# A change to a kernel

A Trainium2 kernel in Tile for eight cores. Each change is traced through the code before it is run; then its result is given, and at the end why.

## The inputs

From the reference program:

~~~python
kernel_name = 'mk_conv_preact_d2_conv_nchw128_r2_985831'
~~~

The reference program's inputs, by name, type and shape, before any split over the cores:

~~~text
x: bfloat16 [16, 64, 64, 64]
L0_conv_w_in: bfloat16 [128, 64]
L0_conv_b_in: bfloat16 [128]
L0_conv_kg_w1: bfloat16 [128, 128]
L0_conv_kg_b1: bfloat16 [128]
L0_conv_kg_w2: bfloat16 [1152, 128]
L0_conv_kg_b2: bfloat16 [1152]
L0_conv_w_out: bfloat16 [64, 128]
L0_conv_b_out: bfloat16 [64]
L1_conv_w_off: bfloat16 [18, 64, 3, 3]
L1_conv_b_off: bfloat16 [18]
L1_conv_w_mask: bfloat16 [9, 64, 3, 3]
L1_conv_b_mask: bfloat16 [9]
L1_conv_w_def: bfloat16 [64, 64, 3, 3]
L1_conv_w_1x1: bfloat16 [64, 91, 1, 1]
L1_conv_b_1x1: bfloat16 [64]
L1_conv_bn_gamma: bfloat16 [64]
L1_conv_bn_beta: bfloat16 [64]
L1_conv_bn_mean: bfloat16 [64]
L1_conv_bn_var: bfloat16 [64]
~~~

## The kernel

This version passes the check below.

~~~python
import contextlib
import numpy as np
import ml_dtypes
import concourse.bass as bass
import concourse.tile as tile
from concourse import mybir
BF = mybir.dt.bfloat16
F32 = mybir.dt.float32
U16 = mybir.dt.uint16
ACT = mybir.ActivationFunctionType
OP = mybir.AluOpType
RNG = 5
MAGIC = 12582912.0
PX = 4096
RING = 6
def input_shard_spec():
    return {"x": (("core_a", "core_b", "hbm"), None, None, None)}
def _first_group(a, ti):
    return (2 * a + ti - 1 - RNG) // 6
def _groups(a, ti):
    lo, hi = 2 * a + ti - 1 - RNG, 2 * a + ti + RNG
    g0 = _first_group(a, ti)
    return [(n, g0 + n) for n in range(3) if 0 <= g0 + n <= 10 and 6 * (g0 + n) <= hi and 6 * (g0 + n) + 5 >= lo]
def _last_group(qd):
    qd = min(qd, 7)
    return max(g for i in range(4) for ti in range(3) for _, g in _groups(4 * qd + i, ti))
def _consts():
    p = np.arange(128)
    bf = ml_dtypes.bfloat16
    ident = np.eye(128)
    sa = np.zeros((32, 128))
    sb = np.zeros((32, 128))
    for lane in range(128):
        b, r, q = lane // 64, lane // 32 % 2, lane % 32
        base = 12 * b + 6 * r
        for hl in range(2):
            sa[base + hl, lane] = 2.0 * (1 + q)
            sb[base + hl, lane] = 2.0 * (1 - q)
            w = 2 if q else 4
            sa[base + w + hl, lane] = -2.0
            sb[base + w + hl, lane] = 2.0
    sa = np.tile(sa, (4, 1))
    sb = np.tile(sb, (4, 1))
    wpk = np.zeros((128, 32))
    for i in range(128):
        wpk[i, (127 - i) // 4] = 16.0 ** ((127 - i) % 4)
    perm = np.zeros((128, 27))
    for t in range(9):
        perm[2 * t, t] = 0.5
        perm[2 * t + 1, 9 + t] = 1.0
        perm[18 + t, 18 + t] = 1.0
    cor = np.zeros((128, 256))
    for t in range(9):
        oob = np.zeros((64, 64))
        for y in range(64):
            for x in range(64):
                oob[y, x] = not (0 <= y + t // 3 - 1 < 64 and 0 <= x + t % 3 - 1 < 64)
        c = np.zeros(256)
        cc = oob[:, [0, 63]].copy()
        cc[0] = 0
        cc[63] = 0
        c[0:128] = -cc.reshape(-1)
        c[128:192] = -oob[0]
        c[192:256] = -oob[63]
        cor[t] = cor[64 + t] = c
    cb = np.concatenate([ident, sa, sb, wpk, perm, cor], axis=1).astype(bf)
    pair = np.where((p[:, None] // 2) == (p[None, :] // 2), 0.5, 0.0)
    a = np.arange(32)
    k = np.arange(9)
    yb = (2 * a[None, :, None] + (p[:, None, None] >= 64) + (k // 3)[None, None, :] - 1) * 0.5 - 0.5
    xb = (p[:, None] % 64) + (k % 3)[None, :] - 1.0
    pg = np.zeros((128, 1))
    for c in range(108):
        pg[c] = 8 * 4369.0 * (c // 6 % 2)
    cf = np.concatenate([pair, yb.reshape(128, -1), xb, pg], axis=1).astype(np.float32)
    cn = np.zeros((3, 32, 9))
    for n in range(3):
        for aa in range(32):
            for kk in range(9):
                cn[n, aa, kk] = 3 * (_first_group(aa, kk // 3) + n) - 1
    cn = np.broadcast_to(cn.reshape(1, -1), (128, 864)).astype(bf)
    return cb, cf, np.ascontiguousarray(cn)
def kernel(tc, ins, outs):
    _body(tc, ins, outs, False)
def _body(tc, ins, outs, solo):
    nc = tc.nc
    pe, dve, act, pool, sp = nc.tensor, nc.vector, nc.scalar, nc.gpsimd, nc.sync
    cb_np, cf_np, cn_np = _consts()
    cb_d = nc.inline_tensor(cb_np, name="c_bf")
    cf_d = nc.inline_tensor(cf_np, name="c_f32")
    cn_d = nc.inline_tensor(cn_np, name="c_cn")
    far_d = nc.dram_tensor("far_tags_scratch", [8, 2, 108, 128], U16)
    tags_d = nc.dram_tensor("tags_scratch", [8, 2, 108, 128], U16)
    pid = None if solo else {e.engine: e.partition_id() for e in (pool, sp)}
    of = outs[0][:, :, :, :].rearrange("b c h w -> (b c) (h w)")
    gat = None if solo else [nc.dram_tensor(f"gathered{q}", [128, 8, 512], BF) for q in range(8)]
    es = contextlib.ExitStack()
    with tc.manual_schedule(engines={mybir.EngineType.PE, mybir.EngineType.Activation, mybir.EngineType.DVE}), es:
        cst = es.enter_context(tc.sbuf_pool(name="cst", bufs=1))
        X1 = cst.tile([128, PX], F32, name="X1")
        G1S = cst.tile([128, 66, 64], BF, name="G1S")
        CB = cst.tile([128, cb_np.shape[1]], BF, name="CB")
        CF = cst.tile([128, cf_np.shape[1]], F32, name="CF")
        CN = cst.tile([128, 3, 288], BF, name="CN")
        ident = CB[:, 0:128]
        SA = CB[:, 128:256]
        SB = CB[:, 256:384]
        WPK = CB[:, 384:416]
        PERM = CB[0:27, 416:443]
        COR = CB[:, 443:699]
        PAIR = CF[:, 0:128]
        YB = CF[:, 128:416].rearrange("p (a k) -> p a k", a=32)
        XB = CF[:, 416:425]
        PG = CF[0:108, 425:426]
        ONE = cst.tile([128, 1], F32, name="ONE")
        NRNG = cst.tile([128, 1], F32, name="NRNG")
        warm_act = cst.tile([128, 1], F32, name="warm_act")
        WD = cst.tile([128, 2, 576], BF, name="WD")
        WOM = cst.tile([128, 64], BF, name="WOM")
        W27 = cst.tile([128, 9, 54], BF, name="W27")
        B54 = cst.tile([128, 54], F32, name="B54")
        EB = cst.tile([128, 32, 2, 64], BF, name="EB")
        OFF = cst.tile([128, 32, 2, 27], F32, name="OFF")
        M = cst.tile([128, 32, 9, 2], F32, name="M")
        TG = [[cst.tile([128, 27, 4, 32], U16, name=f"TG{b}_{s}") for s in range(2)] for b in range(2)]
        RTs = [cst.tile([128, 8, 3, 128], BF, name=f"RT{s}") for s in range(2)]
        ZB = [cst.tile([128, 2, 4, 576], BF, name=f"Z{s}") for s in range(RING)]
        G02 = [ZB[RING - 2 + e][:].rearrange("p b s f -> p (b s f)")[:, 0:4224].rearrange("p (h w) -> p h w", w=64) for e in range(2)]
        with tc.sbuf_pool(name="s1", bufs=1) as s1:
            ps1_cm = tc.psum_pool(name="ps1", bufs=2)
            ps1 = ps1_cm.__enter__()
            def stp(shape, dt, nm):
                return ps1.tile(shape, dt, name=nm, tag="setup")
            X = s1.tile([128, PX], BF, name="X")
            xf = ins["x"][:, :, :, :].rearrange("b c h w -> (b c) (h w)")
            for i in range(4):
                (sp if i % 2 == 0 else act).dma_start(out=X[:, i * 1024:(i + 1) * 1024], in_=xf[:, i * 1024:(i + 1) * 1024])
            sp.dma_start(out=CB[:], in_=cb_d[:, :])
            WI = s1.tile([128, 2, 64], BF, name="WI")
            act.dma_start(out=WI[:, 0, :], in_=ins["L0_conv_w_in"][:, :])
            act.dma_start(out=WI[:, 1, :], in_=ins["L0_conv_w_in"][:, :])
            KW1 = s1.tile([128, 128], BF, name="KW1")
            sp.dma_start(out=KW1[:], in_=ins["L0_conv_kg_w1"][:, :])
            KW2 = s1.tile([128, 9, 128], BF, name="KW2")
            act.dma_start(out=KW2[:], in_=ins["L0_conv_kg_w2"][:, :].rearrange("(c t) h -> c t h", t=9))
            sp.dma_start(out=CF[:], in_=cf_d[:, :])
            cols_b = s1.tile([128, 4], BF, name="cols_b")
            cols = s1.tile([128, 4], F32, name="cols")
            sp.dma_start(out=cols_b[:, 0:1], in_=ins["L0_conv_b_in"][:].unsqueeze(1))
            act.dma_start(out=cols_b[:, 1:2], in_=ins["L0_conv_kg_b1"][:].unsqueeze(1))
            for b in range(2):
                pool.dma_start(out=cols_b[64 * b:64 * b + 64, 2:3], in_=ins["L0_conv_b_out"][:].unsqueeze(1))
            B2 = s1.tile([1, 1152], BF, name="B2")
            sp.dma_start(out=B2[:], in_=ins["L0_conv_kg_b2"][:].unsqueeze(0))
            binr = s1.tile([128, 128], BF, name="binr")
            act.dma_start(out=binr[:], in_=ins["L0_conv_b_in"][:].partition_broadcast(128))
            WOT0 = s1.tile([64, 128], BF, name="WOT0")
            pool.dma_start(out=WOT0[:], in_=ins["L0_conv_w_out"][:, :])
            W27r = s1.tile([27, 576], BF, name="W27r")
            pool.dma_start(out=W27r[0:18, :], in_=ins["L1_conv_w_off"][:, :, :, :].rearrange("k c i j -> k (c i j)"))
            pool.dma_start(out=W27r[18:27, :], in_=ins["L1_conv_w_mask"][:, :, :, :].rearrange("k c i j -> k (c i j)"))
            b27c = s1.tile([27, 1], BF, name="b27c")
            pool.dma_start(out=b27c[0:18, :], in_=ins["L1_conv_b_off"][:].unsqueeze(1))
            pool.dma_start(out=b27c[18:27, :], in_=ins["L1_conv_b_mask"][:].unsqueeze(1))
            W1 = s1.tile([64, 91], BF, name="W1")
            pool.dma_start(out=W1[:], in_=ins["L1_conv_w_1x1"][:, :, :, :].rearrange("o i a b -> o (i a b)"))
            WDF = s1.tile([64, 576], BF, name="WDF")
            pool.dma_start(out=WDF[:], in_=ins["L1_conv_w_def"][:, :, :, :].rearrange("o c i j -> o (c i j)"))
            bnb = s1.tile([64, 5], BF, name="bnb")
            for i, nm in enumerate(["gamma", "beta", "mean", "var"]):
                pool.dma_start(out=bnb[:, i:i + 1], in_=ins["L1_conv_bn_" + nm][:].unsqueeze(1))
            pool.dma_start(out=bnb[:, 4:5], in_=ins["L1_conv_b_1x1"][:].unsqueeze(1))
            pool.dma_start(out=CN[:], in_=cn_d[:, :].rearrange("p (n a) -> p n a", n=3))
            ones = s1.tile([1, 128], BF, name="ones")
            ones9 = s1.tile([128, 1], BF, name="ones9")
            nhalf = s1.tile([128, 1], F32, name="nhalf")
            XP = s1.tile([128, 66, 66], BF, name="XP")
            W1s = s1.tile([64, 192], BF, name="W1s")
            mxn = s1.tile([128, 2], F32, name="mxn")
            dve.memset(nhalf[:], -0.5)
            dve.memset(ONE[:], 1.0)
            dve.memset(NRNG[:], -RNG / 2)
            dve.memset(ones[:], 1.0)
            dve.memset(ones9[:], 1.0)
            dve.memset(mxn[:], 0.0)
            for e in (0, 65):
                dve.memset(XP[:, e, :], 0.0)
                dve.memset(XP[:, :, e:e + 1], 0.0)
                dve.memset(G1S[:, e, :], 0.0)
                for g in G02:
                    dve.memset(g[:, e, :], 0.0)
            dve.memset(G02[0][:, :, 0:1], 0.0)
            dve.memset(G02[1][:, :, 63:64], 0.0)
            pool.memset(W27[:], 0.0)
            pool.memset(W1s[:], 0.0)
            for b in range(2):
                pool.memset(WD[64 * (1 - b):64 * (1 - b) + 64, b, :], 0.0)
            def warm(n):
                wt = ps1.tile([128, 256], F32, name="warm", tag="wo")
                for _ in range(n):
                    pe.matmul(wt[:], lhsT=ident, rhs=CB[:, 0:256], start=True, stop=True)
            def gn_stats(st, nm):
                mv = s1.tile([128, 2], F32, name=nm + "mv")
                dve.bn_aggr(mv[:], st[:].rearrange("p a b -> p (a b)"))
                dve.scalar_tensor_tensor(mv[:, 1:2], mv[:, 0:1], mv[:, 0:1], mv[:, 1:2], op0=OP.mult, op1=OP.add)
                pp = stp([128, 2], F32, nm + "pp")
                pe.matmul(pp[:], lhsT=PAIR, rhs=mv[:], start=True, stop=True)
                warm(25 if nm == "g1" else 20)
                gm = s1.tile([128, 4], F32, name=nm + "gm")
                dve.tensor_copy(gm[:, 0:2], pp[:])
                dve.scalar_tensor_tensor(gm[:, 2:3], gm[:, 0:1], gm[:, 0:1], gm[:, 1:2], op0=OP.mult, op1=OP.subtract)
                dve.tensor_scalar(gm[:, 2:3], gm[:, 2:3], -1.0, 0.0, op0=OP.mult, op1=OP.max)
                dve.tensor_scalar(gm[:, 2:3], gm[:, 2:3], 1e-5, None, op0=OP.add)
                pool.tensor_tensor(gm[:, 2:3], gm[:, 2:3], nhalf[:], op=OP.pow)
                dve.scalar_tensor_tensor(gm[:, 3:4], gm[:, 0:1], -1.0, gm[:, 2:3], op0=OP.mult, op1=OP.mult)
                return mv, gm
            st1 = s1.tile([128, 8, 6], F32, name="st1")
            for i in range(8):
                dve.bn_stats(st1[:, i, :], X[:, 512 * i:512 * i + 512])
            warm(7)
            w_inT = s1.tile([128, 128], F32, name="w_inT")
            t0 = stp([128, 128], BF, "t0")
            pe.transpose(t0[:], WI[:].rearrange("p a b -> p (a b)"), ident)
            act.copy(w_inT[:], t0[:])
            w1T = s1.tile([128, 128], F32, name="w1T")
            t1 = stp([128, 128], BF, "t1")
            pe.transpose(t1[:], KW1[:], ident)
            act.copy(w1T[:], t1[:])
            w2T = s1.tile([128, 9, 128], BF, name="w2T")
            for h in range(2):
                n = 5 - h
                t3 = stp([128, n, 128], BF, "t3")
                for i in range(n):
                    pe.transpose(t3[:, i, :], KW2[:, 5 * h + i, :], ident)
                act.copy(w2T[:, 5 * h:5 * h + n, :], t3[:])
            warm(4)
            w_outT = s1.tile([128, 64], BF, name="w_outT")
            t2 = stp([128, 64], BF, "t2")
            pe.transpose(t2[:], WOT0[:], ident[0:64, 0:64])
            act.copy(w_outT[:], t2[:])
            pool.tensor_copy(cols[:, 0:3], cols_b[:, 0:3])
            bo2 = cols[:, 2:3]
            mv1, gm1 = gn_stats(st1, "g1")
            for b in range(2):
                h = slice(64 * b, 64 * b + 64)
                dve.tensor_scalar(mxn[h, b:b + 1], mv1[h, 0:1], gm1[h, 2:3], gm1[h, 3:4], op0=OP.mult, op1=OP.add)
            for i in range(4):
                dst = XP[:, 1 + 16 * i:17 + 16 * i, 1:65]
                src = X[:, 1024 * i:1024 * i + 1024].rearrange("p (h w) -> p h w", w=64)
                act.activation(dst, src, ACT.Identity, scale=gm1[:, 2:3], bias=gm1[:, 3:4])
            pl = stp([128, 2], F32, "pl")
            pe.matmul(pl[:], lhsT=w_inT[:], rhs=mxn[:], start=True, stop=True)
            pooled = s1.tile([128, 2], F32, name="pooled")
            dve.tensor_scalar(pooled[:], pl[:], cols[:, 0:1], None, op0=OP.add)
            warm(5)
            hp = stp([128, 2], F32, "hp")
            pe.matmul(hp[:], lhsT=w1T[:], rhs=pooled[:], start=True, stop=True)
            hc = s1.tile([128, 2], F32, name="hc")
            dve.tensor_scalar(hc[:], hp[:], cols[:, 1:2], 0.0, op0=OP.add, op1=OP.max)
            warm(6)
            HB = s1.tile([128, 2, 2, 64], BF, name="HB")
            hcb = hc[:].unsqueeze(2).to_broadcast([128, 2, 64])
            dve.tensor_copy(HB[:, 0], hcb)
            dve.tensor_tensor(HB[:, 1], hcb, HB[:, 0], op=OP.subtract)
            Mt = s1.tile([128, 9, 128], BF, name="Mt")
            KBr = s1.tile([128, 9, 128], BF, name="KBr")
            KB = s1.tile([128, 128], BF, name="KB")
            b2v = B2[:].rearrange("p (c t) -> p t c", t=9)
            kps = []
            for i in range(3):
                kp = ps1.tile([128, 3, 128], F32, name="kp", tag=f"y{i % 2}")
                for hl in range(2):
                    pe.matmul(kp[:], lhsT=HB[:, hl].rearrange("p b c -> p (b c)"), rhs=w2T[:, 3 * i:3 * i + 3, :], start=hl == 0, stop=False)
                pe.matmul(kp[:], lhsT=ones[:], rhs=b2v[:, 3 * i:3 * i + 3, :], start=False, stop=True)
                dve.tensor_tensor(Mt[:, 3 * i:3 * i + 3, :], kp[:], w_inT[:].unsqueeze(1).to_broadcast([128, 3, 128]), op=OP.mult)
                kps.append(kp)
            for i in range(3):
                dve.tensor_tensor(KBr[:, 3 * i:3 * i + 3, :], kps[i][:], binr[:].unsqueeze(1).to_broadcast([128, 3, 128]), op=OP.mult)
            for b in range(2):
                sp.dma_start(out=KB[64 * b:64 * b + 9, :], in_=KBr[64 * b:64 * b + 1, :, :])
            mb = s1.tile([128, 2], F32, name="mb")
            st2 = s1.tile([128, 8, 6], F32, name="st2")
            ysl = {}
            def conv(ch):
                ys = [ps1.tile([128, 8, 64], F32, name=f"y{b}", tag=f"y{b}") for b in range(2)]
                for t in range(9):
                    ti, tj = divmod(t, 3)
                    for b in range(2):
                        pe.matmul(ys[b][:], lhsT=Mt[64 * b:64 * b + 64, t, :],
                                  rhs=XP[64 * b:64 * b + 64, 8 * ch + ti:8 * ch + ti + 8, tj:tj + 64], start=t == 0, stop=False)
                if ch == 0:
                    for b in range(2):
                        mp = stp([128, 1], F32, "mp")
                        pe.matmul(mp[:], lhsT=KB[64 * b:64 * b + 9, :], rhs=ones9[64 * b:64 * b + 9, :], start=True, stop=True)
                        dve.tensor_copy(mb[:, b:b + 1], mp[:])
                for b in range(2):
                    kb, rows = KB[64 * b:64 * b + 9, :], slice(64 * b, 64 * b + 9)
                    for e in range(2):
                        if ch == 7 * e:
                            pe.matmul(ys[b][:, 7 * e, :], lhsT=kb, rhs=COR[rows, 128 + 64 * e:192 + 64 * e], start=False, stop=False)
                    pe.matmul(ys[b][:, :, 0:64:63], lhsT=kb, rhs=COR[rows, 16 * ch:16 * ch + 16], start=False, stop=True)
                hms = []
                for b in range(2):
                    hm = s1.tile([128, 512], BF, name="hm", bufs=4)
                    act.activation(hm[:], ys[b][:].rearrange("p a c -> p (a c)"), ACT.Mish, bias=mb[:, b:b + 1])
                    hms.append(hm)
                ysl[ch] = hms
            def proj(ch):
                op_ = ps1.tile([128, 512], F32, name="wo", tag="wo")
                for b in range(2):
                    pe.matmul(op_[64 * b:64 * b + 64, :], lhsT=w_outT[:], rhs=ysl[ch][b][:], start=True, stop=True)
                xs = X1[:, 512 * ch:512 * ch + 512]
                dve.scalar_tensor_tensor(xs, op_[:], bo2, X[:, 512 * ch:512 * ch + 512], op0=OP.add, op1=OP.add)
                dve.bn_stats(st2[:, ch, :], xs)
            bn = s1.tile([64, 8], F32, name="bn")
            W1aT = s1.tile([64, 64], BF, name="W1aT")
            bcol = s1.tile([64, 128], BF, name="bcol")
            ebs = s1.tile([128, 64], BF, name="ebs")
            wdv = WDF[:].rearrange("o (c t) -> o t c", t=9)
            def wprep0():
                pool.tensor_copy(bn[:, 0:5], bnb[:])
                pool.tensor_scalar(bn[:, 5:6], bn[:, 3:4], 1e-5, None, op0=OP.add)
                pool.tensor_tensor(bn[:, 5:6], bn[:, 5:6], nhalf[0:64, :], op=OP.pow)
                pool.tensor_tensor(bn[:, 5:6], bn[:, 5:6], bn[:, 0:1], op=OP.mult)
                pool.tensor_tensor(bn[:, 6:7], bn[:, 4:5], bn[:, 2:3], op=OP.subtract)
                pool.tensor_tensor(bn[:, 6:7], bn[:, 6:7], bn[:, 5:6], op=OP.mult)
                pool.tensor_tensor(bn[:, 6:7], bn[:, 6:7], bn[:, 1:2], op=OP.add)
                pool.tensor_tensor(bn[:, 7:8], bn[:, 5:6], bn[:, 5:6], op=OP.add)
                pool.tensor_copy(bcol[:], bn[:, 6:7].to_broadcast([64, 128]))
                bbc = s1.tile([27, 128], BF, name="bbc")
                pool.tensor_copy(bbc[:], b27c[:].to_broadcast([27, 128]))
                w27p = stp([128, 9, 27], F32, "w27p")
                w27v = W27r[:].rearrange("o (c t) -> o t c", t=9)
                for b in range(2):
                    for t in range(9):
                        pe.matmul(w27p[64 * b:64 * b + 64, t, :], lhsT=w27v[:, t, :], rhs=PERM, start=True, stop=True)
                b54p = stp([128, 27], F32, "b54p")
                pe.matmul(b54p[:], lhsT=bbc[:], rhs=PERM, start=True, stop=True)
                for b in range(2):
                    act.copy(W27[64 * b:64 * b + 64, :, 27 * b:27 * b + 27], w27p[64 * b:64 * b + 64])
                    act.copy(B54[:, 27 * b:27 * b + 27], b54p[:])
                act.activation(W1s[:, 0:64], W1[:, 0:64], ACT.Copy, scale=bn[:, 5:6])
                act.activation(W1s[:, 160:169], W1[:, 64:82:2], ACT.Copy, scale=bn[:, 7:8])
                act.activation(W1s[:, 169:178], W1[:, 65:82:2], ACT.Copy, scale=bn[:, 5:6])
                act.activation(W1s[:, 178:187], W1[:, 82:91], ACT.Copy, scale=bn[:, 5:6])
            def wprep1():
                t5 = stp([128, 2, 64], BF, "t5")
                pe.transpose(t5[0:64, 0, :], W1s[:, 0:64], ident[0:64, 0:64])
                pe.transpose(t5[:, 1, :], W1s[:, 64:192], ident[0:64, 0:64])
                act.copy(W1aT[:], t5[0:64, 0, :])
                act.copy(WOM[:], t5[:, 1, :])
                ebp = stp([128, 64], F32, "ebp")
                pe.matmul(ebp[:], lhsT=bcol[:], rhs=ident[0:64, 0:64], start=True, stop=True)
                act.copy(ebs[:], ebp[:])
                pool.tensor_copy(EB[:].rearrange("p a b o -> p (a b) o"), ebs[:].unsqueeze(1).to_broadcast([128, 64, 64]))
            def wprep2():
                for k0, k1 in ((0, 5), (5, 9)):
                    wp = stp([128, k1 - k0, 64], F32, "wp")
                    for k in range(k0, k1):
                        for b in range(2):
                            pe.matmul(wp[64 * b:64 * b + 64, k - k0, :], lhsT=wdv[:, k, :], rhs=W1aT[:], start=True, stop=True)
                    for b in range(2):
                        h = slice(64 * b, 64 * b + 64)
                        act.copy(WD[h, b, 64 * k0:64 * k1], wp[h].rearrange("p k o -> p (k o)"))
            def zeros():
                for s in range(RING - 2):
                    pool.memset(ZB[s][:, :, 0, :], 0.0)
                for s in range(2):
                    pool.memset(RTs[s][:], 0.0)
                    for b in range(2):
                        pool.memset(TG[b][s][64 * (1 - b):64 * (1 - b) + 64], 0)
            fillers = {1: [zeros], 2: [wprep0], 4: [wprep1], 5: [wprep2]}
            conv(0)
            for ch in range(8):
                if ch < 7:
                    conv(ch + 1)
                for u in fillers.get(ch, []):
                    u()
                proj(ch)
            warm(18)
            _, gm2 = gn_stats(st2, "g2")
            ps1_cm.__exit__(None, None, None)
            ps_o = es.enter_context(tc.psum_pool(name="ps_o", bufs=2, reuse_waits="tile"))
            ps_m = es.enter_context(tc.psum_pool(name="ps_m", bufs=4, reuse_waits="tile"))
            ps_b = es.enter_context(tc.psum_pool(name="ps_b", bufs=2, reuse_waits="tile"))
            cuts = [0, 17, 33, 49, 64]
            sc, bi = gm2[:, 2:3], gm2[:, 3:4]
            x1v = X1[:].rearrange("p (h w) -> p h w", w=64)
            def apply(i):
                src, r = x1v[:, cuts[i]:cuts[i + 1]], slice(1 + cuts[i], 1 + cuts[i + 1])
                act.activation(G1S[:, r, :], src, ACT.Identity, scale=sc, bias=bi)
                dve.tensor_scalar(G02[0][:, r, 1:64], src[:, :, 0:63], sc, bi, op0=OP.mult, op1=OP.add)
                (pool if i >= 1 else dve).tensor_scalar(G02[1][:, r, 0:63], src[:, :, 1:64], sc, bi, op0=OP.mult, op1=OP.add)
            shifted = [G02[0], G1S[:], G02[1]]
            opts = {}
            def off_mm(c):
                opts[c] = opt = (ps_b if c < 2 else ps_o).tile([128, 8, 54], F32, name="opt", tag="pb" if c < 2 else "O")
                for i in range(8):
                    a = 8 * c + i
                    for t in range(9):
                        ti, tj = divmod(t, 3)
                        pe.matmul(opt[:, i, :], lhsT=shifted[tj][:, 2 * a + ti:2 * a + ti + 2, :],
                                  rhs=W27[:, t, :], start=t == 0, stop=t == 8)
            def off_evac(c):
                oc = OFF[:, 8 * c:8 * c + 8]
                dve.tensor_tensor(oc.rearrange("p a b k -> p a (b k)"), opts[c][:], B54[:].unsqueeze(1).to_broadcast([128, 8, 54]), op=OP.add)
            def off_mask(c):
                oc = OFF[:, 8 * c:8 * c + 8]
                act.activation(M[:, 8 * c:8 * c + 8], oc[:, :, :, 18:27].rearrange("p a b k -> p a k b"), ACT.Sigmoid)
            evac_n = [0]
            early = [True]
            def evac(out, in_):
                evac_n[0] += 1
                if not early[0] and evac_n[0] % (3 if evac_n[0] > 80 else 6) == 0:
                    dve.tensor_copy(out, in_)
                else:
                    act.copy(out, in_)
            def zgen_units(g, slot=None):
                zb = ZB[g % RING if slot is None else slot]
                def unit(sl, h, b):
                    def run():
                        j = 3 * g + sl
                        zp = ps_m.tile([128, 288], F32, name="zp", tag="m")
                        pe.matmul(zp[:], lhsT=G1S[:, 1 + 2 * j:3 + 2 * j, :],
                                  rhs=WD[:, b, 288 * h:288 * h + 288], start=True, stop=True)
                        evac(zb[:, b][:, 1 + sl, 288 * h:288 * h + 288], zp[:])
                    return run
                def zero(sl):
                    def run():
                        for b in range(2):
                            pool.memset(zb[:, b][:, 1 + sl, :], 0.0)
                    return run
                us = []
                for sl in range(3):
                    if 3 * g + sl >= 32:
                        us.append(zero(sl))
                    else:
                        us += [unit(sl, h, b) for h in range(2) for b in range(2)]
                return us
            zs, later = [], []
            for g in range(_last_group(0) + 1):
                for at, u in enumerate(zgen_units(g)):
                    (zs if at % 4 < 2 else later).append(u)
            def zpop(k):
                for u in zs[:k]:
                    u()
                del zs[:k]
            for c in range(4):
                apply(c)
        s2 = es.enter_context(tc.sbuf_pool(name="s2", bufs=1, reuse_waits="tile"))
        chunks = [(0, 1), (1, 1), (2, 2), (4, 2), (6, 2)]
        chunk_of = {q: (i, q - q0) for i, (q0, nq) in enumerate(chunks) for q in range(q0, q0 + nq)}
        def prep_units(c, far=None):
            q0, nq = chunks[c] if far is None else (c, 1)
            a0, na = 4 * q0, 4 * nq
            F = 18 * na
            oc = OFF[:, a0:a0 + na]
            mc = M[:, a0:a0 + na].rearrange("p a k b -> p (a k b)")
            RT = RTs[c % 2 if far is None else 1][:, 0:na]
            first = c < 2 or far is not None
            groups = CN[:, :, 9 * a0:9 * a0 + 9 * na] if far is None else far[:]
            td = tags_d if far is None else far_d
            def t_(name, shape, dt=F32):
                return s2.tile([128] + shape, dt, name=name, tag=f"{name}{nq}" if far is None else f"far_{name}", bufs=2 if first and far is None else 1)
            V = {}
            def akb(t):
                return t.rearrange("p (a k b) -> p a k b", a=na, k=9)
            def u_y():
                z, f = t_("z", [F]), t_("f", [F])
                j = t_("j", [2, F], BF)
                dve.tensor_tensor(akb(z[:]), oc[:, :, :, 0:9].rearrange("p a b k -> p a k b"),
                                  YB[:, a0:a0 + na].unsqueeze(3).to_broadcast([128, na, 9, 2]), op=OP.add)
                dve.tensor_scalar(f[:], z[:], MAGIC, MAGIC, op0=OP.add, op1=OP.subtract)
                dve.tensor_tensor(z[:], z[:], f[:], op=OP.subtract)
                dve.scalar_tensor_tensor(j[:, 0], z[:], 0.0, f[:], op0=OP.is_ge, op1=OP.add)
                dve.tensor_copy(j[:, 1], f[:])
                V.update(z=z, j=j)
            def u_w():
                z, VW = V["z"], t_("VW", [F, 2, 3])
                dve.scalar_tensor_tensor(z[:], z[:], -1.0, z[:], op0=OP.mult, op1=OP.max)
                dve.tensor_tensor(VW[:, :, 0, 0], z[:], mc, op=OP.mult)
                dve.scalar_tensor_tensor(VW[:, :, 1, 0], mc, 0.5, VW[:, :, 0, 0], op0=OP.mult, op1=OP.subtract)
                V.update(VW=VW)
            def u_x():
                xc, H4, fx = t_("xc", [F]), t_("H4", [F, 2], BF), t_("fx", [F, 2])
                dve.tensor_tensor(akb(xc[:]), oc[:, :, :, 9:18].rearrange("p a b k -> p a k b"),
                                  XB.unsqueeze(1).unsqueeze(3).to_broadcast([128, na, 9, 2]), op=OP.add)
                for v in range(2):
                    dve.tensor_scalar(H4[:, :, v], xc[:], 32.0 - v, 4.0, op0=OP.is_ge, op1=OP.mult)
                V.update(fx=fx, H4=H4, xc=xc)
            def u_vw():
                VW, fx = V["VW"], V["fx"]
                dve.scalar_tensor_tensor(fx[:], V["H4"][:], -8.0, V["xc"][:].unsqueeze(2).to_broadcast([128, F, 2]), op0=OP.mult, op1=OP.add)
                dve.tensor_tensor(VW[:, :, :, 1:3], VW[:, :, :, 0:1].to_broadcast([128, F, 2, 2]),
                                  fx[:].unsqueeze(2).to_broadcast([128, F, 2, 2]), op=OP.mult)
            def rt(hl):
                return RT.rearrange("p a j (g q) -> p (a j) g q", g=4)[:, :, 0:3, hl:24:2]
            def vwv():
                return V["VW"][:].rearrange("p (a j g b) r i -> p (a j) g (b r i)", a=na, j=3, g=3, b=2)
            def u_hi():
                act.copy(rt(0), vwv())
            def u_om():
                act.copy(RT[:, :, 0:2, 96:114], oc[:, :, :, 0:18])
                act.copy(RT[:, :, 0:2, 114:123], M[:, a0:a0 + na].rearrange("p a k b -> p a b k"))
            def u_lo():
                (dve if first else pool).tensor_tensor(rt(1), vwv(), rt(0), op=OP.subtract)
            def u_t1():
                t1 = t_("t1", [2, 3, 9 * na, 2], BF)
                for r in range(2):
                    (dve if first else pool).tensor_tensor(
                        t1[:, r], V["j"][:, r].rearrange("p (ak b) -> p ak b", b=2).unsqueeze(1).to_broadcast([128, 3, 9 * na, 2]),
                        groups.unsqueeze(3).to_broadcast([128, 3, 9 * na, 2]), op=OP.subtract)
                V.update(t1=t1)
            def u_t2():
                t1, t2 = V["t1"], t_("t2", [2, 3, 9 * na, 2], BF)
                f1 = t1[:].rearrange("p r n c b -> p (r n c b)")
                dve.tensor_scalar(f1, f1, 0.0, None, op0=OP.max)
                dve.scalar_tensor_tensor(t2[:].rearrange("p r n c b -> p (r n c b)"), f1, 3.0, f1, op0=OP.is_le, op1=OP.mult)
                V.update(t2=t2, T=t_("T", [2, 9 * na, 2, 2, 3], BF))
            def u_T(r, v):
                def run():
                    eng = pool if (r, v) in (((0, 0),) if first else ((0, 0), (0, 1), (1, 0))) else dve
                    eng.tensor_tensor(V["T"][:, :, :, r, v, :].rearrange("p b c n -> p c b n"),
                                      V["t2"][:, r].rearrange("p n c b -> p c b n"),
                                      V["H4"][:, :, v].rearrange("p (c b) -> p c b", b=2).unsqueeze(3).to_broadcast([128, 9 * na, 2, 3]), op=OP.add)
                return run
            def u_tag():
                tp = ps_m.tile([108, 2, na, 32], F32, name="tp", tag="m")
                T = V["T"][:].rearrange("p b (a k) r v n -> p b a (k r v n)", k=9)
                for b in range(2):
                    for i in range(na):
                        pe.matmul(tp[:, b, i, :], lhsT=T[:, b, i], rhs=WPK, start=True, stop=True)
                tgs = s2.tile([108, 2, nq, 128], U16, name="tgs", tag=f"tgs{nq}" if far is None else "far_tgs", bufs=2 if far is None else 1)
                act.activation(tgs[:].rearrange("p b q e -> p (b q e)"), tp[:].rearrange("p b a e -> p (b a e)"), ACT.Identity, bias=PG)
                for b in range(2):
                    sp.dma_start(out=td[q0:q0 + nq, b].rearrange("q p e -> p q e"), in_=tgs[:, b])
            Ts = [u_T(r, v) for r in range(2) for v in range(2)]
            return [u_y, u_x, u_t1, u_t2] + Ts + [u_w, u_vw, u_hi, u_om, u_lo, u_tag]
        Rt = {}
        def tag_loads(qd, far=False):
            slot, td = (1, far_d) if far else (qd % 2, tags_d)
            for x0, x1, v in ((1, 32, 0), (0, 1, 1)):
                for b in range(2):
                    tg = TG[b][slot]
                    for r in range(2):
                        src = td[qd, b].rearrange("(k r v n) e -> r v k (n e)", k=9, r=2, v=2)
                        lo = 64 * b + 32 * r
                        sp.dma_start(out=tg[lo + x0:lo + x1].rearrange("p (k n) t e -> p k (n t e)", k=9),
                                     in_=src[r, v].partition_broadcast(x1 - x0))
        def r_units(qd, far=False):
            rt_, at = (RTs[1], 0) if far else (RTs[chunk_of[qd][0] % 2], 4 * chunk_of[qd][1])
            def unit(j):
                def run():
                    if j == 0:
                        Rt[qd] = s2.tile([128, 3, 512], BF, name="R", tag="far_R" if far else "R", bufs=1 if far else 2)
                    rp = ps_m.tile([128, 4, 128], BF, name="rp", tag="m")
                    for i in range(4):
                        pe.transpose(rp[:, i, :], rt_[:, at + i, j, :], ident)
                    evac(Rt[qd][:, j, :], rp[:].rearrange("p a b -> p (a b)"))
                return run
            return [unit(j) for j in range(3)]
        Ot, Ss, pas, pbs = {}, {}, {}, {}
        def init_o(qd):
            Ot[qd] = O = ps_o.tile([128, 4, 2, 64], F32, name="O", tag="O")
            pe.matmul(O[:], lhsT=ident, rhs=EB[:, 4 * qd:4 * qd + 4], start=True, stop=False)
            for b in range(2):
                for i in range(4):
                    pe.matmul(O[:, i, b, :], lhsT=Rt[qd][96:128, b, 128 * i:128 * i + 128], rhs=WOM[96:128, :], start=False, stop=False)
        steps = [(qd, k) for qd in range(8) for k in range(9)]
        def do_pa(s):
            qd, k = steps[s]
            j, g = divmod(k, 3)
            pas[s] = ps_m.tile([128, 512], F32, name="pa", tag="m")
            pe.matmul(pas[s][:], lhsT=SA[32 * g:32 * g + 32, :], rhs=Rt[qd][32 * g:32 * g + 32, j, :], start=True, stop=True)
        def do_pb(s):
            qd, k = steps[s]
            j, g = divmod(k, 3)
            pbs[s] = ps_b.tile([128, 512], F32, name="pb", tag="pb")
            pe.matmul(pbs[s][:], lhsT=SB[32 * g:32 * g + 32, :], rhs=Rt[qd][32 * g:32 * g + 32, j, :], start=True, stop=True)
        def pair_ab(s):
            for i in range(s, s + 2):
                do_pa(i)
            for i in range(s, s + 2):
                do_pb(i)
            for i in range(s, s + 2):
                do_s(i)
        def do_s(s, far=False):
            sa_ = s2.tile([128, 512], BF, name="sa_", tag="sa_", bufs=2)
            S = s2.tile([128, 512], BF, name="S", tag="far_S" if far else "S", bufs=1 if far else 6)
            act.activation(sa_[:], pas.pop(s)[:], ACT.Relu)
            dve.scalar_tensor_tensor(S[:], pbs.pop(s)[:], 0.0, sa_[:], op0=OP.max, op1=OP.min)
            Ss[s] = S
        def sparse(s, i0, i1):
            qd, k = steps[s]
            S, O = Ss[s], Ot[qd]
            for i in range(i0, i1):
                gl = _groups(4 * qd + i, k // 3)
                for b in range(2):
                    for gi, (n, gg) in enumerate(gl):
                        last = k == 8 and i == 3 and b == 1 and gi == len(gl) - 1
                        pe.matmul_sparse(O[:, i, b, :], lhsT=S[:, 128 * i:128 * i + 128], tags=TG[b][qd % 2][:, 3 * k + n, i, :],
                                         rhs=ZB[gg % RING][:, b][:, :, 64 * k:64 * k + 64], start=False, stop=last)
        def far_flag():
            big = s2.tile([128, 32, 2, 9], BF, name="big")
            hit = s2.tile([128, 2], F32, name="hit")
            dy = OFF[:, :, :, 0:9]
            for e, sign in enumerate((1.0, -1.0)):
                act.activation(big[:], dy, ACT.Relu, scale=sign, bias=NRNG[:], accum_out=hit[:, e:e + 1])
            return hit
        def far_count(hit):
            cnt = ps_m.tile([1, 1], F32, name="cnt", tag="m")
            for e in range(2):
                pe.matmul(cnt[:], lhsT=hit[:, e:e + 1], rhs=ONE[:], start=e == 0, stop=e == 1)
            flag = s2.tile([1, 1], F32, name="flag")
            act.copy(flag[:], cnt[:])
            return flag[:].bitcast(mybir.dt.int32)
        def far_pass(kept):
            far = s2.tile([128, 3, 36], BF, name="far")
            for sl in range(3):
                pool.memset(ZB[3 + sl][:, :, 0, :], 0.0)
            for m in range(4):
                for n in range(3):
                    dve.memset(far[:, n, :], float(3 * (3 * m + n) - 1))
                    if 3 * m + n <= 10:
                        for u in zgen_units(3 * m + n, 3 + n):
                            u()
                for qd in range(8):
                    us = prep_units(qd, far)
                    for u in us:
                        u()
                    tag_loads(qd, True)
                    for u in r_units(qd, True):
                        u()
                    O = ps_o.tile([128, 4, 2, 64], F32, name="O", tag="O")
                    eb = EB[:, 4 * qd:4 * qd + 4]
                    todo = [(k, i, b, n) for k in range(9) for i in range(4) for b in range(2) for n in range(3)
                            if 3 * m + n <= 10 and 3 * m + n not in [g for _, g in _groups(4 * qd + i, k // 3)]]
                    pe.matmul(O[:], lhsT=ident, rhs=eb, start=True, stop=not todo)
                    for k in range(9):
                        if any(t[0] == k for t in todo):
                            do_pa(9 * qd + k)
                            do_pb(9 * qd + k)
                            do_s(9 * qd + k, True)
                        for t in todo:
                            if t[0] == k:
                                _, i, b, n = t
                                pe.matmul_sparse(O[:, i, b, :], lhsT=Ss[9 * qd + k][:, 128 * i:128 * i + 128], tags=TG[b][1][:, 3 * k + n, i, :],
                                                 rhs=ZB[3 + n][:, b][:, :, 64 * k:64 * k + 64], start=False, stop=t == todo[-1])
                    act.copy(eb, O[:])
            for now, before in zip((Rt, Ss), kept):
                now.clear()
                now.update(before)
        SOt = {}
        def send(cc, qd, oq):
            if solo:
                sp.dma_start(out=of[0:128, 512 * qd:512 * qd + 512], in_=oq[:])
            else:
                cc.remote_dma_broadcast_einops(gat[qd][:, :, :], oq[:], remote_sem=cc.sems[qd], repeat="R p f -> S p R f")
        def fetch(cc, qds, eng):
            if not solo:
                for q in qds:
                    cc.wait_inc(cc.sems[q], 16, acquire=[gat[q][:, :, :]])
                for arm in tc.Switch({eng.engine: pid[eng.engine]}, 8):
                    if arm == 0:
                        for q in qds:
                            eng.dma_start(out=of[:, 512 * q:512 * q + 512].rearrange("(r p) f -> p r f", p=128), in_=gat[q][:, :, :])
        def finish_units(cc, qd):
            def u1():
                SO = s2.tile([128, 4, 128], BF, name="SO", tag="SO", bufs=2)
                act.activation(SO[:].rearrange("p a b -> p (a b)"), Ot.pop(qd)[:].rearrange("p a b o -> p (a b o)"), ACT.Silu)
                SOt[qd] = SO
            def u2():
                fp = ps_m.tile([128, 4, 128], BF, name="fp", tag="m")
                for i in range(4):
                    pe.transpose(fp[:, i, :], SOt[qd][:, i, :], ident)
                sl = slice(512 * qd, 512 * qd + 512)
                oq = s2.tile([128, 512], BF, name="oq", tag="oq", bufs=4)
                dve.tensor_tensor(oq[:], fp[:].rearrange("p a b -> p (a b)"), X1[:, sl], op=OP.add)
                send(cc, qd, oq)
            return [u1, u2]
        def main(cc):
            main_(cc)
        def main_(cc):
            zdone = _last_group(0) + 1
            p0, p1 = prep_units(0), prep_units(1)
            def run(us):
                for u in us:
                    u()
            act.activation(warm_act[:], ONE[:], ACT.Sigmoid)
            off_mm(0)
            off_evac(0)
            off_mm(1)
            run(p0[:8])
            off_evac(1)
            zpop(4)
            off_mask(0)
            off_mm(2)
            zpop(5)
            p0[-1]()
            tag_loads(0)
            off_mask(1)
            off_mm(3)
            run(p0[8:12])
            off_evac(2)
            off_evac(3)
            hit = far_flag()
            run(p0[12:-1])
            zpop(3)
            run(r_units(0))
            flag = far_count(hit)
            off_mask(2)
            off_mask(3)
            act.activation(warm_act[:], ONE[:], ACT.Silu)
            pair_ab(0)
            run(p1[:8])
            with tc.If(nc.values_load(flag) == 0, preferred_fallthrough_block=False) as near:
                pass
            with near.Else():
                far_pass((dict(Rt), dict(Ss)))
            early[0] = False
            init_o(0)
            zpop(100)
            n = len(steps)
            zq = later
            pend = {s: [] for s in range(n + 1)}
            side = {s: [] for s in range(n + 1)}
            def sp_put(table, qd, slots, units):
                for at, u in zip(slots, units):
                    table[9 * qd + at].append(u)
            sp_put(side, 0, (0, 0, 0, 1, 1), p1[8:-1])
            sp_put(pend, 0, (0,), p1[-1:])
            for c, q, slots in ((2, 0, (1, 2, 3, 5, 6, 6, 6, 6, 4, 7, 8, 9, 9, 10)),
                                (3, 1, (2, 3, 4, 5, 6, 6, 6, 6, 10, 11, 12, 13, 14, 10)),
                                (4, 3, (2, 3, 4, 5, 6, 6, 6, 6, 10, 11, 12, 13, 14, 10))):
                us = prep_units(c)
                sp_put(side, q, slots[:-1], us[:-1])
                sp_put(pend, q, slots[-1:], us[-1:])
            for qd in range(8):
                if qd < 7:
                    sp_put(pend, qd, (2, 3, 4), r_units(qd + 1))
                    sp_put(side, qd, (2,), [lambda q=qd + 1: tag_loads(q)])
                if qd > 0:
                    f1, f2 = finish_units(cc, qd - 1)
                    sp_put(side, qd, (0,), [f1])
                    sp_put(pend, qd, (int(qd < 7),), [f2])
                if qd == 4:
                    sp_put(side, qd, (6,), [lambda: fetch(cc, (0, 1, 2), pool)])
            zlast = 10
            for s in range(n):
                qd, k = steps[s]
                if k == 0:
                    while zdone <= zlast and zdone - RING < (8 * qd - 6) // 6 and zdone <= _last_group(qd + 1 + min(qd, 1)):
                        zq += zgen_units(zdone)
                        zdone += 1
                if s == 1:
                    for r in range(RING - 2, RING):
                        pool.memset(ZB[r][:, :, 0, :], 0.0)
                for _ in range(1 + (qd == 0)):
                    if zq:
                        zq.pop(0)()
                if s < 2:
                    pair_ab(2 * s + 2)
                elif s % 2 == 0 and s + 2 < n:
                    for i in range(s + 2, s + 4):
                        if steps[i][1] == 0:
                            init_o(steps[i][0])
                    if s + 4 < n:
                        pair_ab(s + 4)
                for u in side[s]:
                    u()
                sparse(s, 0, 2)
                for _ in range(1 + (qd == 0)):
                    if zq:
                        zq.pop(0)()
                for u in pend[s]:
                    u()
                sparse(s, 2, 4)
            for u in finish_units(cc, 7):
                u()
            fetch(cc, (3, 4, 5, 6, 7), sp)
        if solo:
            main(None)
        else:
            with tc.collective(replica_groups=[list(range(8))], shared_outs=[g[:, :, :] for g in gat], sems=8) as cc:
                main(cc)
~~~

## The check

Each version is built for the chip and then run in the instruction-level simulator with its race detector on. The run must end, and the outputs must be finite and agree with the reference within bounds. A version can fail by a data race, a semaphore race, a deadlock, NaN or inf, wrong values, a read of memory that it has not written, or a refusal by the build. The simulator fills memory that was never written with NaN and refuses most reads of bytes that still belong to an earlier tile. Tile gives a tile its slot at its first write; tiles of one tag take their slots in the order in which the code first writes them, while other ready work may be reordered; a deadlock over slots is found when the kernel is built.

## Change 1, to the kernel above

~~~diff
--- before.py
+++ after.py
@@ -93,7 +93,10 @@
     tags_d = nc.dram_tensor("tags_scratch", [8, 2, 108, 128], U16)
     pid = None if solo else {e.engine: e.partition_id() for e in (pool, sp)}
     of = outs[0][:, :, :, :].rearrange("b c h w -> (b c) (h w)")
-    gat = None if solo else [nc.dram_tensor(f"gathered{q}", [128, 8, 512], BF) for q in range(8)]
+    gat = None if solo else [nc.dram_tensor(f"gathered{q}", [128, 8, 512], BF) for q in range(7)]
+    pieces = [(512 * q, 512) for q in range(7)] + [(512 * 7, 256), (512 * 7 + 256, 256)]
+    if not solo:
+        gat += [nc.dram_tensor(f"gathered7{h}", [128, 8, 256], BF) for h in range(2)]
     es = contextlib.ExitStack()
     with tc.manual_schedule(engines={mybir.EngineType.PE, mybir.EngineType.Activation, mybir.EngineType.DVE}), es:
         cst = es.enter_context(tc.sbuf_pool(name="cst", bufs=1))
@@ -651,11 +654,12 @@
                 now.clear()
                 now.update(before)
         SOt = {}
-        def send(cc, qd, oq):
+        def send(cc, p, oq):
+            c0, n = pieces[p]
             if solo:
-                sp.dma_start(out=of[0:128, 512 * qd:512 * qd + 512], in_=oq[:])
+                sp.dma_start(out=of[0:128, c0:c0 + n], in_=oq)
             else:
-                cc.remote_dma_broadcast_einops(gat[qd][:, :, :], oq[:], remote_sem=cc.sems[qd], repeat="R p f -> S p R f")
+                cc.remote_dma_broadcast_einops(gat[p][:, :, :], oq, remote_sem=cc.sems[p], repeat="R p f -> S p R f")
         def fetch(cc, qds, eng):
             if not solo:
                 for q in qds:
@@ -663,20 +667,25 @@
                 for arm in tc.Switch({eng.engine: pid[eng.engine]}, 8):
                     if arm == 0:
                         for q in qds:
-                            eng.dma_start(out=of[:, 512 * q:512 * q + 512].rearrange("(r p) f -> p r f", p=128), in_=gat[q][:, :, :])
+                            c0, w = pieces[q]
+                            eng.dma_start(out=of[:, c0:c0 + w].rearrange("(r p) f -> p r f", p=128), in_=gat[q][:, :, :])
         def finish_units(cc, qd):
+            halves = [slice(0, 4)] if qd < 7 else [slice(0, 2), slice(2, 4)]
             def u1():
                 SO = s2.tile([128, 4, 128], BF, name="SO", tag="SO", bufs=2)
-                act.activation(SO[:].rearrange("p a b -> p (a b)"), Ot.pop(qd)[:].rearrange("p a b o -> p (a b o)"), ACT.Silu)
+                O = Ot.pop(qd)
+                for h in halves:
+                    act.activation(SO[:, h].rearrange("p a b -> p (a b)"), O[:, h].rearrange("p a b o -> p (a b o)"), ACT.Silu)
                 SOt[qd] = SO
             def u2():
-                fp = ps_m.tile([128, 4, 128], BF, name="fp", tag="m")
-                for i in range(4):
-                    pe.transpose(fp[:, i, :], SOt[qd][:, i, :], ident)
-                sl = slice(512 * qd, 512 * qd + 512)
                 oq = s2.tile([128, 512], BF, name="oq", tag="oq", bufs=4)
-                dve.tensor_tensor(oq[:], fp[:].rearrange("p a b -> p (a b)"), X1[:, sl], op=OP.add)
-                send(cc, qd, oq)
+                for n, h in enumerate(halves):
+                    fp = ps_m.tile([128, 4, 128], BF, name="fp", tag="m")
+                    for i in range(h.start, h.stop):
+                        pe.transpose(fp[:, i, :], SOt[qd][:, i, :], ident)
+                    cs = slice(128 * h.start, 128 * h.stop)
+                    dve.tensor_tensor(oq[:, cs], fp[:, h].rearrange("p a b -> p (a b)"), X1[:, 512 * qd + cs.start:512 * qd + cs.stop], op=OP.add)
+                    send(cc, qd + n, oq[:, cs])
             return [u1, u2]
         def main(cc):
             main_(cc)
@@ -711,15 +720,20 @@
             off_mask(2)
             off_mask(3)
             act.activation(warm_act[:], ONE[:], ACT.Silu)
+            run(p1[:8])
             pair_ab(0)
-            run(p1[:8])
             with tc.If(nc.values_load(flag) == 0, preferred_fallthrough_block=False) as near:
                 pass
             with near.Else():
                 far_pass((dict(Rt), dict(Ss)))
-            early[0] = False
+            wt = ps_o.tile([128, 256], F32, name="warm", tag="O")
+            def warm2(k):
+                for _ in range(k):
+                    pe.matmul(wt[:], lhsT=ident, rhs=CB[:, 0:256], start=True, stop=True)
             init_o(0)
             zpop(100)
+            warm2(12)
+            early[0] = False
             n = len(steps)
             zq = later
             pend = {s: [] for s in range(n + 1)}
@@ -768,6 +782,8 @@
                         pair_ab(s + 4)
                 for u in side[s]:
                     u()
+                if s < 7:
+                    warm2(2)
                 sparse(s, 0, 2)
                 for _ in range(1 + (qd == 0)):
                     if zq:
@@ -777,9 +793,9 @@
                 sparse(s, 2, 4)
             for u in finish_units(cc, 7):
                 u()
-            fetch(cc, (3, 4, 5, 6, 7), sp)
+            fetch(cc, (3, 4, 5, 6, 7, 8), sp)
         if solo:
             main(None)
         else:
-            with tc.collective(replica_groups=[list(range(8))], shared_outs=[g[:, :, :] for g in gat], sems=8) as cc:
+            with tc.collective(replica_groups=[list(range(8))], shared_outs=[g[:, :, :] for g in gat], sems=9) as cc:
                 main(cc)
~~~

### Trace

**1. Hunks, in order.**
- `gat`: seven [128,8,512] DRAM tensors plus two [128,8,256]. `pieces` lists nine (column, width) pairs.
- `send(cc, p, oq)`: indexed by piece; takes an AP instead of a tile; uses `cc.sems[p]`.
- `fetch`: column range taken from `pieces[q]`.
- `finish_units`: quarter 7 is split into two halves, for the Silu, transposes (`fp`, PSUM tag `m`), add and send. `oq` is shared by both halves.
- Before the branch: `run(p1[:8])` moves ahead of `pair_ab(0)`.
- After the branch: new PSUM tile `wt` from `ps_o`, tag `O`; `warm2(12)` after `zpop(100)`; `early[0] = False` moves below them.
- Main loop: `warm2(2)` when `s < 7`, after `side[s]`.
- Tail: fetch of pieces 3 to 8; `sems=9`.

**2. Pieces and columns.** Pieces 0 to 6 cover columns 0 to 3583, piece 7 covers 3584 to 3839, piece 8 covers 3840 to 4095. Together they cover 4096 with no overlap. For qd = 7, `send(cc, qd + n, oq[:, cs])` gives p = 7 with columns 0:256 and p = 8 with 256:512 of `oq`, both matching the 256 width of `gat[7]` and `gat[8]`. For qd < 7, n is 0 and `halves` is `[slice(0, 4)]`, so p = qd and the width is 512. The lists index correctly because `gat += [...]` appends indices 7 and 8.

**3. Semaphores.** Each piece has its own entry in `cc.sems`, and `sems=9` gives indices 0 to 8. `fetch(cc, (0, 1, 2), pool)` and `fetch(cc, (3, 4, 5, 6, 7, 8), sp)` wait for each of the nine once, `cc.wait_inc(cc.sems[q], 16, acquire=[gat[q][:, :, :]])`. The amount per piece is unchanged, and two sends never share a semaphore. The internals of the collective are not printed; nothing in these lines makes two pieces meet one wait.

**4. Last quarter's compute.** `O[:, h]` with h = 0:2 is [128,2,2,64], flattened to 256; `SO[:, h]` is [128,2,128], also 256. Both Silus write disjoint parts of one `SO`, and `u2` transposes `SOt[7][:, 0..1]` and then `[:, 2..3]`. Does a half `fp` get read where it was not written? For n = 1 the transposes write `fp[:, 2:4]` and the add reads `fp[:, h]` with the same h, so only written bytes are read. `X1` columns are 512*7 + 0:256 and + 256:512. Two `fp` tiles pass through tag `m` with 4 slots, and each is released by its own add.

**5. The moved `p1[:8]`.** Those eight units are `u_y, u_x, u_t1, u_t2` and four `u_T`: DVE and Pool work on SBUF reading `OFF`, `YB`, `XB`, `CN`. `off_evac(0)` and `off_evac(1)` precede them; chunk 1 covers quarter 1, a = 4..7, inside `off_evac(0)`. They take no PSUM and do not read what `pair_ab(0)` writes. `pair_ab(0)` still precedes `far_pass((dict(Rt), dict(Ss)))`, so `Ss[0]` and `Ss[1]` are in `kept`.

**6. Shape and legality of `wt`.** [128,256] F32 is 1024 bytes, within a 2 KiB bank. `pe.matmul(wt[:], lhsT=ident, rhs=CB[:, 0:256], start=True, stop=True)` has bf16 operands already loaded. `wt` is never read; it sits in its own slot, so its `start=True` bit clears do not reach the accumulation of another live `O`. The Trainium skill's PSUM page states that such a clear covers the whole 2 KiB bank, so a separate bank is needed, and the separate slot gives it. Two slots of tag `O`, four of `m`, two of `pb` make 8 banks, unchanged.

**7. Slots of tag `O`, `bufs=2`.** Before the branch, `off_mm(2)` and `off_mm(3)` take the two slots; both are emptied by `off_evac(2)` and `off_evac(3)`. Inside the Else, each `O` of `far_pass` is emptied by `act.copy(eb, O[:])`. After the branch the first writes in code order are:
- `init_o(0)` writes `Ot[0]`: one slot.
- `warm2(12)` writes `wt`: the other slot. The `ps_o.tile` call earlier does not count, since the slot comes at the first write.

Both slots are now held. When is each given up? `Ot[0]` is last read by `f1` of `finish_units(cc, 0)`, put at `side`, qd = 1, slot 0, which is s = 9. `wt` is last written by `warm2(2)` at the largest s with `s < 7`, which is s = 6.

**8. When is the third `O` tile needed?** From the loop:
- s = 0: `pair_ab(2)`; s = 1: `pair_ab(4)`; each then `warm2(2)`.
- s = 2: range(4, 6), steps (0,4), (0,5): no `init_o`; `pair_ab(6)`.
- s = 4: range(6, 8), steps (0,6), (0,7): none.
- s = 6: range(8, 10), steps[8] = (0,8), steps[9] = (1,0). Here `steps[i][1] == 0`, so `init_o(1)` runs.

At s = 6 the code writes `init_o(1)` first, then `pair_ab(10)`, then `side[6]`, then `if s < 7: warm2(2)`. So `Ot[1]`'s first matmul needs a slot while `wt` still has two matmuls ahead of it in the code.

**9. Could the order be changed to escape?** `tc.manual_schedule(engines={mybir.EngineType.PE, ...})` fixes TensorE to the written order, and both `init_o(1)` and `warm2(2)` are on TensorE. `init_o(1)` waits for `wt` or `Ot[0]`. `wt`'s release depends on all its accessors, including the s = 6 matmuls, queued behind `init_o(1)` on the same engine. `Ot[0]`'s release needs `sparse(6..8)` of TensorE, also behind. Neither can happen first: a cycle. Same-engine write-after-write does not help, because the slot is still in use by a tile with later writes. In the earlier version the second slot was free at this point, since no `wt` existed.

**10. Remaining: `early[0]` moved.** It only makes the `zpop(100)` copies go to ScalarE; `evac_n` still counts. Harmless to values.

**11. Weighing.** The send split, semaphores and half-width operands close. The certain fault is over the two slots of tag `O`: at s = 6 `init_o(1)` needs a slot held by `wt`, whose last writes come after it on the same in-order engine. It does not depend on data or timing, and a cycle over slots is found when the kernel is built. Forecast: a deadlock reported at build time.

Verdict before the run: it deadlocks (chance of passing: 4 in 100).

### Result

The version deadlocked.

~~~text
concourse.bass_interp.DeadlockException: Deadlock detected!
Tile O_11556 (needed by I-11557, InstMatmult from kernel.py::568) is waiting for a slot of tag 'O' (without tag= or offset=, a tile's tag is its name) of pool 'ps_o' (bufs=2); all of that tag's slots are held by O_11189, warm_11188.
If the tiles on a line above must be live at the same time, raise bufs= for their tag or give some of them another tag.
Core 0, ins I-11558, InstMatmult from kernel.py::571 deadlocked waiting for instruction I-11557, InstMatmult from kernel.py::568 to start in instruction I-11558
Core 0, ins I-11559, InstMatmult from kernel.py::571 deadlocked waiting for instruction I-11557, InstMatmult from kernel.py::568 to start in instruction I-11559
Core 0, ins I-11559, InstMatmult from kernel.py::571 deadlocked waiting for instruction I-11558, InstMatmult from kernel.py::571 to start in instruction I-11559
Core 0, ins I-11560, InstMatmult from kernel.py::571 deadlocked waiting for instruction I-11559, InstMatmult from kernel.py::571 to start in instruction I-11560
Core 0, ins I-11561, InstMatmult from kernel.py::571 deadlocked waiting for instruction I-11558, Inst
~~~

## Trying a fix

Step 8, closed by step 9, found it: O_11556 is `Ot[1]`, O_11189 `Ot[0]`, warm_11188 `wt`. I-11557 is the first matmul of `init_o(1)` at s = 6. The repair must end `wt` at s = 5, since `Ot[0]` is needed longer and PSUM has no spare bank.

~~~diff
--- before.py
+++ after.py
@@ -783,5 +783,5 @@
                 for u in side[s]:
                     u()
-                if s < 7:
+                if s < 6:
                     warm2(2)
                 sparse(s, 0, 2)
~~~

The last warm matmuls now come at s = 5, ahead of `init_o(1)` on TensorE, so `wt` frees its slot without waiting for anything behind it. `Ot[2]` comes at s = 16, after the Silu of `Ot[0]` at s = 9. Only two of 26 unread matmuls go, and no bank is added. The remaining risk is a fault in the split send or the ninth semaphore that the build-time deadlock hid; the widths and counts agree, so it weighs little. Chance of passing: 90 in 100.

The patched version passed the check.

The pass confirms that `wt`, last written at s = 5, gives its slot up in time for `init_o(1)`, and it showed no second fault; the patched version was not run on a chip. The patch cures the fault for the check without added order. It gives up the two warm matmuls of s = 6. That `wt` "must end" at s = 5 was too strict: by the code, the `warm2(2)` of s = 6 could stay if it were written ahead of that trip's `init_o` block, because only its place after `init_o(1)` closes the cycle. No run shown tested that placement.

## Why change 1 failed

The deciding rule comes from the code and from Tile's release. Tag `O` has two bufs, PE keeps its written order under `manual_schedule`, and a tile's slot is freed only after all its accessors. A filler that nobody reads holds its slot until its last write all the same. Before the change only `Ot[0]` held a slot of the tag when `init_o(1)` came, so the second one was free.

On a chip. The build stops while the instructions are being ordered, so no program exists and nothing reaches a chip.

The trace in hindsight. The forecast was right, and by the right cause. Steps 7 to 9 decided it, and the message names the same two holders. The recount holds: `steps[9]` = (1, 0), `f1` of quarter 0 at 9*1 + 0 = 9, and two, four and two PSUM slots making eight banks. The patched version's pass settles, for the simulator and for the version as a whole, the doubts over nine semaphores, half-width sends and the moved `p1[:8]`, since it keeps all of them; no run tested one of them alone. The trace named no second fault. Step 3 noted that the collective's internals are not printed.

To carry over. When a filler tile is added to a pool tag whose slots the later code already needs, find its last access in the fixed engine order and check that it comes before the first write of the next tile that needs its slot.
